# # Cross-attention pipeline: a batch's third output chunk moved into the next step, and the query projection moved to the end of the step, with waits rearranged

A Trainium2 kernel in raw Bass, reviewed for correctness before it was run.

## The reference

~~~python
import numpy as np
import jax
import jax.numpy as jnp
def _softmax(x, axis=-1):
    return jax.nn.softmax(x, axis=axis)
def _gelu(x):
    return jax.nn.gelu(x, approximate=True)
def _silu(x):
    return jax.nn.silu(x)
def _sigmoid(x):
    return jax.nn.sigmoid(x)
def _layernorm(x, axis=-1, eps=1e-05):
    m = jnp.mean(x, axis=axis, keepdims=True)
    v = jnp.var(x, axis=axis, keepdims=True)
    return (x - m) / jnp.sqrt(v + eps)
def _scatter_add(tgt, idx, src, axis=0):
    return tgt.at[idx].add(src)
def _segment_sum(src, seg, n):
    return jax.ops.segment_sum(src, seg, n)
kernel_name = 'mk_xattn_seq_d1_seqx_r4_860e7f'
def setup_inputs(seed: int=0):
    np.random.seed(seed)
    _w = jnp.asarray
    def _rec_inputs():
        import jax
        import jax.numpy as jnp
        _rk = jax.random.key(seed)
        x = -0.000296 + 1 * jax.random.normal(jax.random.fold_in(_rk, 1), (8, 256, 320), jnp.float32)
        _lenS = 256 - jax.random.randint(jax.random.fold_in(_rk, 7), (8,), 0, max(1, 256 // 4) + 1, jnp.int32)
        _lenS2 = 120 - jax.random.randint(jax.random.fold_in(_rk, 8), (8,), 0, max(1, 120 // 4) + 1, jnp.int32)
        _ctx_2048P = jax.random.normal(jax.random.fold_in(_rk, 11), (8, 16, 512), jnp.float32)
        _ctx_2048c = jax.random.dirichlet(jax.random.fold_in(_rk, 511), 0.3 * jnp.ones((16,), jnp.float32), (8, 120))
        _ctx_2048t = jnp.einsum('bsk,bkd->bsd', _ctx_2048c, _ctx_2048P)
        _ctx_2048t = _ctx_2048t * jax.lax.rsqrt(jnp.mean(jnp.square(_ctx_2048t)) + 1e-12) * 0.953939
        ctx_2048 = 0.00118529 + 0.99962 * (_ctx_2048t + 0.3 * jax.random.normal(jax.random.fold_in(_rk, 611), (8, 120, 512), jnp.float32))
        fside_Bx4x4_0 = jax.random.uniform(jax.random.fold_in(_rk, 12), (8, 4, 4), jnp.float32, 0.0, 0.981965)
        return (x, ctx_2048, fside_Bx4x4_0)
    x, ctx_2048, fside_Bx4x4_0 = _rec_inputs()
    def _L0_xattn_setup():
        import jax, jax.numpy as jnp
        import numpy as np
        HEADS = 20
        NUM_IP_TOKENS = 4
        NUM_DUMMY_TOKENS = 4
        IP_SCALE = 1.0
        ASPECT_RATIO = 1.0
        NEG = -10000.0
        def _grid_hw(seq_len, aspect_ratio):
            width = int((seq_len / aspect_ratio) ** 0.5)
            height = seq_len // width
            while width * height != seq_len:
                if width * height < seq_len:
                    width += 1
                else:
                    width -= 1
                height = seq_len // width
            return (height, width)
        def _sdpa(q, k, v, mask=None):
            dh = q.shape[-1]
            scores = jnp.einsum('bhqd,bhkd->bhqk', q, k) / jnp.sqrt(jnp.asarray(dh, q.dtype))
            if mask is not None:
                scores = scores + mask
            probs = jax.nn.softmax(scores, axis=-1)
            return jnp.einsum('bhqk,bhkd->bhqd', probs, v)
        def _split_heads(x, heads):
            b, l, d = x.shape
            return x.reshape(b, l, heads, d // heads).transpose(0, 2, 1, 3)
        def _merge_heads(x):
            b, h, l, dh = x.shape
            return x.transpose(0, 2, 1, 3).reshape(b, l, h * dh)
        def _ip_mask(bbox, batch_size, seq_len, dtype):
            M = bbox.shape[1]
            height, width = _grid_hw(seq_len, ASPECT_RATIO)
            x = jnp.linspace(0.0, 1.0, width, dtype=dtype)
            y = jnp.linspace(0.0, 1.0, height, dtype=dtype)
            yg, xg = jnp.meshgrid(y, x, indexing='ij')
            xg = xg.reshape(-1)
            yg = yg.reshape(-1)
            x1, y1, x2, y2 = (bbox[..., 0:1], bbox[..., 1:2], bbox[..., 2:3], bbox[..., 3:4])
            inside = (xg >= x1) & (xg <= x2) & (yg >= y1) & (yg <= y2)
            ip_mask = jnp.where(inside, 0.0, NEG).astype(dtype)
            ip_mask = jnp.transpose(ip_mask, (0, 2, 1))[:, None]
            ip_mask = jnp.repeat(ip_mask, NUM_IP_TOKENS // M, axis=-1)
            dummy = jnp.where(jnp.any(inside, axis=1), NEG, 0.0).astype(dtype)
            dummy = jnp.repeat(dummy[:, None, :, None], NUM_DUMMY_TOKENS, axis=-1)
            return jnp.concatenate([dummy, ip_mask], axis=-1)
        key = jax.random.key(seed)
        ks = jax.random.split(key, 12)
        B, S, D, C = (4, 1024, 320, 512)
        text_len, M = (77, 4)
        hidden_states = jax.random.normal(ks[0], (B, S, D), jnp.float32)
        encoder_hidden_states = jax.random.normal(ks[1], (B, text_len + NUM_IP_TOKENS + NUM_DUMMY_TOKENS, C), jnp.float32)
        p1 = jax.random.uniform(ks[2], (B, M, 2), jnp.float32)
        p2 = jax.random.uniform(ks[3], (B, M, 2), jnp.float32)
        bbox = jnp.concatenate([jnp.minimum(p1, p2), jnp.maximum(p1, p2)], axis=-1)
        s = 0.02
        w_q = jax.random.normal(ks[4], (D, D), jnp.float32) * s
        w_k = jax.random.normal(ks[5], (C, D), jnp.float32) * s
        w_v = jax.random.normal(ks[6], (C, D), jnp.float32) * s
        w_k_ip = jax.random.normal(ks[7], (C, D), jnp.float32) * s
        w_v_ip = jax.random.normal(ks[8], (C, D), jnp.float32) * s
        w_out = jax.random.normal(ks[9], (D, D), jnp.float32) * s
        b_out = jnp.zeros((D,), jnp.float32)
        return {'hidden_states': hidden_states, 'encoder_hidden_states': encoder_hidden_states, 'bbox': bbox, 'w_q': w_q, 'w_k': w_k, 'w_v': w_v, 'w_k_ip': w_k_ip, 'w_v_ip': w_v_ip, 'w_out': w_out, 'b_out': b_out}
    _L0_xattn_all = _L0_xattn_setup()
    _L0_xattn_in = {k: v for k, v in _L0_xattn_all.items() if k in ('w_q', 'w_k', 'w_v', 'w_k_ip', 'w_v_ip', 'w_out', 'b_out')}
    del _L0_xattn_all
    return {'x': x, 'ctx_2048': ctx_2048, 'fside_Bx4x4_0': fside_Bx4x4_0, 'L0_xattn_w_q': _L0_xattn_in['w_q'], 'L0_xattn_w_k': _L0_xattn_in['w_k'], 'L0_xattn_w_v': _L0_xattn_in['w_v'], 'L0_xattn_w_k_ip': _L0_xattn_in['w_k_ip'], 'L0_xattn_w_v_ip': _L0_xattn_in['w_v_ip'], 'L0_xattn_w_out': _L0_xattn_in['w_out'], 'L0_xattn_b_out': _L0_xattn_in['b_out']}
def reference(x, ctx_2048, fside_Bx4x4_0, L0_xattn_w_q, L0_xattn_w_k, L0_xattn_w_v, L0_xattn_w_k_ip, L0_xattn_w_v_ip, L0_xattn_w_out, L0_xattn_b_out):
    import jax
    import jax.numpy as jnp
    def _L0_xattn_ref(hidden_states, encoder_hidden_states, bbox, w_q, w_k, w_v, w_k_ip, w_v_ip, w_out, b_out):
        import jax, jax.numpy as jnp
        import numpy as np
        HEADS = 20
        NUM_IP_TOKENS = 4
        NUM_DUMMY_TOKENS = 4
        IP_SCALE = 1.0
        ASPECT_RATIO = 1.0
        NEG = -10000.0
        def _grid_hw(seq_len, aspect_ratio):
            width = int((seq_len / aspect_ratio) ** 0.5)
            height = seq_len // width
            while width * height != seq_len:
                if width * height < seq_len:
                    width += 1
                else:
                    width -= 1
                height = seq_len // width
            return (height, width)
        def _sdpa(q, k, v, mask=None):
            dh = q.shape[-1]
            scores = jnp.einsum('bhqd,bhkd->bhqk', q, k) / jnp.sqrt(jnp.asarray(dh, q.dtype))
            if mask is not None:
                scores = scores + mask
            probs = jax.nn.softmax(scores, axis=-1)
            return jnp.einsum('bhqk,bhkd->bhqd', probs, v)
        def _split_heads(x, heads):
            b, l, d = x.shape
            return x.reshape(b, l, heads, d // heads).transpose(0, 2, 1, 3)
        def _merge_heads(x):
            b, h, l, dh = x.shape
            return x.transpose(0, 2, 1, 3).reshape(b, l, h * dh)
        def _ip_mask(bbox, batch_size, seq_len, dtype):
            M = bbox.shape[1]
            height, width = _grid_hw(seq_len, ASPECT_RATIO)
            x = jnp.linspace(0.0, 1.0, width, dtype=dtype)
            y = jnp.linspace(0.0, 1.0, height, dtype=dtype)
            yg, xg = jnp.meshgrid(y, x, indexing='ij')
            xg = xg.reshape(-1)
            yg = yg.reshape(-1)
            x1, y1, x2, y2 = (bbox[..., 0:1], bbox[..., 1:2], bbox[..., 2:3], bbox[..., 3:4])
            inside = (xg >= x1) & (xg <= x2) & (yg >= y1) & (yg <= y2)
            ip_mask = jnp.where(inside, 0.0, NEG).astype(dtype)
            ip_mask = jnp.transpose(ip_mask, (0, 2, 1))[:, None]
            ip_mask = jnp.repeat(ip_mask, NUM_IP_TOKENS // M, axis=-1)
            dummy = jnp.where(jnp.any(inside, axis=1), NEG, 0.0).astype(dtype)
            dummy = jnp.repeat(dummy[:, None, :, None], NUM_DUMMY_TOKENS, axis=-1)
            return jnp.concatenate([dummy, ip_mask], axis=-1)
        B, S, D = hidden_states.shape
        residual = hidden_states
        end_pos = encoder_hidden_states.shape[1] - (NUM_IP_TOKENS + NUM_DUMMY_TOKENS)
        text = encoder_hidden_states[:, :end_pos]
        ip_h = encoder_hidden_states[:, end_pos:]
        q = _split_heads(hidden_states @ w_q, HEADS)
        k = _split_heads(text @ w_k, HEADS)
        v = _split_heads(text @ w_v, HEADS)
        out_text = _sdpa(q, k, v)
        out_text = _merge_heads(out_text)
        mask_ip = _ip_mask(bbox, B, S, hidden_states.dtype)
        k_ip = _split_heads(ip_h @ w_k_ip, HEADS)
        v_ip = _split_heads(ip_h @ w_v_ip, HEADS)
        out_ip = _merge_heads(_sdpa(q, k_ip, v_ip, mask=mask_ip))
        out = out_text + IP_SCALE * out_ip
        out = out @ w_out + b_out
        out = out + residual
        return out
    x = _L0_xattn_ref(x, ctx_2048, fside_Bx4x4_0, L0_xattn_w_q, L0_xattn_w_k, L0_xattn_w_v, L0_xattn_w_k_ip, L0_xattn_w_v_ip, L0_xattn_w_out, L0_xattn_b_out)
    return x
_drawn_inputs = setup_inputs
def setup_inputs(seed=0):
    import zlib
    import numpy as np
    out = dict(_drawn_inputs(seed))
    spreads = {'L0_xattn_b_out': (0.0, 0.1)}
    factors = {'L0_xattn_w_q': 5.564, 'L0_xattn_w_k': 8.0, 'L0_xattn_w_k_ip': 6.296}
    for name, (base, spread) in spreads.items():
        noise = np.random.default_rng([zlib.crc32(name.encode()), seed]).standard_normal(out[name].shape)
        drawn = base * np.exp(spread * noise) if base else spread * noise
        out[name] = jnp.asarray(drawn.astype(out[name].dtype))
    for name, factor in factors.items():
        out[name] = (out[name] * factor).astype(out[name].dtype)
    return out
~~~

## The kernel before

This version passed the check below.

Parts that the change does not touch are left out, as marked.

~~~python
import itertools
from contextlib import ExitStack
import concourse.bass as bass
from concourse import mybir
F32 = mybir.dt.float32
F32R = mybir.dt.float32r
ALU = mybir.AluOpType
ACT = mybir.ActivationFunctionType
X = mybir.AxisListType.X
P = 128
B, S, D, C = 8, 256, 320, 512
H, DH = 20, 16
TEXT, IP = 112, 8
KEYS = TEXT + IP
BOX = IP // 2
GRID = 16
PAIRS = H // 2
QT = S // P
CC = C // P
XC = 3
DP = XC * P
GROUP = 4
GROUPS = H // GROUP
HPC = P // DH
SCALE = float(DH) ** -0.5
NEG = -10000.0 / SCALE
STACK = 3 * 32
SHIFT = 4
XG = 0
YG = XG + 1
SECOND = YG + QT
LOWER = SECOND + 1
SHIFT_ROWS = LOWER + 1
SMALL = SHIFT_ROWS + 2
IDENT = SMALL
SUM_COLS = IDENT + P
BLOCK = SUM_COLS + 3 * 32
CONSTS = BLOCK + DP
def constants():
# ... lines 40 to 55 left out
    for j in range(XC):
        d = np.arange(P)
        own = d // DH if j < 2 else d // 32
        c[:, BLOCK + j * P:BLOCK + (j + 1) * P] = head[:, None] == own[None, :]
    return c
def build(nc, xT, x, ctxT, ctx_ipT, bbox, wq, wk, wv, wk_ip, wv_ip, w_out, b_out, consts, out):
    ctx = ExitStack()
    with ctx:
        def sb(name, shape, dt=F32):
            return ctx.enter_context(nc.sbuf_tensor(name, shape, dt))
        def sem(name):
            return ctx.enter_context(nc.semaphore(name))
        k_dram = nc.dram_tensor("k_dram", (2, PAIRS, 2, DH, B, KEYS), F32, kind="Internal").ap()
        vip_dram = nc.dram_tensor("vip_dram", (IP, B, DP), F32, kind="Internal").ap()
        q_dram = nc.dram_tensor("q_dram", (2, 2, DP // 32, 32, S), F32, kind="Internal").ap()
# ... lines 71 to 129 left out
        bank = [ctx.enter_context(nc.psum_tensor(f"bank{i}", [P, 512], F32)) for i in range(8)]
# ... lines 131 to 152 left out
        a_ready, a_max, a_used = sem("a_ready"), sem("a_max"), sem("a_used")
        shift_ready, sh_done, sl_done, shift_in = (sem(n) for n in ("shift_ready", "sh_done", "sl_done", "shift_in"))
        ipm_done, ipd_done, ipe_done, ipz_done, ipr_done, ipp_done = (
            sem(n) for n in ("ipm_done", "ipd_done", "ipe_done", "ipz_done", "ipr_done", "ipp_done"))
        ipt_ready, pih_done, pil_done = sem("ipt_ready"), sem("pih_done"), sem("pil_done")
        vm_done, viph_done, vip_done = sem("vm_done"), sem("viph_done"), sem("vip_done")
        oip_ready, oi_done = sem("oip_ready"), sem("oi_done")
        b_ready, p_done, z_ready, oz_ready = (sem(n) for n in ("b_ready", "p_done", "z_ready", "oz_ready"))
        log_done, seed_done, zr_done, rz_done = (sem(n) for n in ("log_done", "seed_done", "zr_done", "rz_done"))
        ot_done, on_done, onh_done, onl_done = (sem(n) for n in ("ot_done", "on_done", "onh_done", "onl_done"))
        out_ready, xb_done, y_done, y_stored = (sem(n) for n in ("out_ready", "xb_done", "y_done", "y_stored"))
        splits = []
        for j in range(CC):
            splits.append((wk_ctx_in[j], 32, wk_h[:, j, :], wk_l[:, j, :], w_raw[:, 0, j, :]))
            splits.append((wk_ctx_in[j], 32, *(t[:, j, half_keys[0]] for t in (ctx_h, ctx_l, ctx_raw))))
        FIRST_SPLIT = len(splits)
        splits.append((kip_in, 32, cip_h[:], cip_l[:], cip_raw[:]))
        splits.append((kip_in, 32, wkip_h[:], wkip_l[:], w_raw[:, 1]))
        KIP_SPLIT = len(splits)
        splits.append((wq_in, 16, wq_h[:], wq_l[:], wq_raw[:]))
        Q_SPLIT = len(splits)
        splits.append((ctx_in, 16, *(t[:, :, half_keys[1]] for t in (ctx_h, ctx_l, ctx_raw))))
        K_SPLIT = len(splits)
        wo_raw, wvip_raw = w_raw[:, 0, 0:XC, 0:D], w_raw[:, 1]
        wvip_h, wvip_l = wkip_h, wkip_l
        EARLY = 6
        pair_parts = (slice(0, EARLY), slice(EARLY, PAIRS))
        whole = slice(0, PAIRS)
        def loads(c, part):
            return c + 1 if part == 0 or c == 0 else c
        late_splits = [(wv_in, wv_h[:], wv_l[:], wv_raw[:]), (vip_w_in, wvip_h[:], wvip_l[:], wvip_raw),
                       (wo_in, wo_h[:], wo_l[:], wo_raw)]
        def chunk_heads(c):
            if c < 2:
                return [(j, 4 * c + j, ab, ab) for ab in range(2) for j in range(4)]
            return [(j, 8 + j // 2, j % 2, 2) for j in range(4)]
        def exists(b):
            return not isinstance(b, int) or 0 <= b < B
        def b_banks(b):
            return b_bank if exists(b + 1) else b_bank + a_bank
        def sums_apart(b, c):
            return not exists(b + 1) and c > 0
        def sums(b, k, c):
            return a_bank[c - 1][:, 0:S] if sums_apart(b, c) else oz_bank[(k + c) % 2][:, S:2 * S]
        def ip_bank(b, k, part):
            return oz_bank[(k + part) % 2] if exists(b + 2) else spare[part]
        def every_step(engine, step):
            for b in range(B):
                step(b, b % 2)
        block = ctx.enter_context(nc.Block())
        @block.sync
        def _(sp):
            for j in range(CC):
                sp.dma_start(w_raw[:, 0, j, :], wk[:, j, :]).then_inc(wk_ctx_in[j], 16)
                sp.dma_start(ctx_raw[:, j, half_keys[0]], ctxT[:, j, half_keys[0]]).then_inc(wk_ctx_in[j], 16)
            sp.dma_start(con[:, 0:SMALL], consts[:, 0:SMALL]).then_inc(grid_in, 16)
            sp.dma_start(box[:].rearrange("p b m c -> p (b m c)"), bbox.partition_broadcast(P)).then_inc(box_in, 16)
            sp.dma_start(cip_raw[:], ctx_ipT).then_inc(kip_in, 16)
            sp.dma_start(w_raw[:, 1], wk_ip).then_inc(kip_in, 16)
            sp.dma_start(x_raw[:], xT[0]).then_inc(x_in, 16)
            sp.dma_start(wq_raw[:], wq).then_inc(wq_in, 16)
            sp.dma_start(ctx_raw[:, :, half_keys[1]], ctxT[:, :, half_keys[1]]).then_inc(ctx_in, 16)
            sp.dma_start(wv_raw[:], wv).then_inc(wv_in, 16)
            sp.dma_start(con[:, SMALL:], consts[:, SMALL:]).then_inc(con_in, 16)
            sp.wait_ge(high, KIP_SPLIT)
            sp.wait_ge(low, KIP_SPLIT)
            sp.dma_start(wvip_raw, wv_ip).then_inc(vip_w_in, 16)
            sp.dma_start(wo_raw, w_out).then_inc(wo_in, 16)
            sp.dma_start(bias[:], b_out.partition_broadcast(P)).then_inc(bias_in, 16)
            def keys(c, k, blk, part):
                pairs = whole if c == 1 else pair_parts[part]
                for ab in range(2):
                    r = 32 * blk + DH * ab
# ... lines 226 to 235 left out
            def queries(c, k, part):
                sp.wait_ge(q_stored, 16 * 2 * (c + 1))
                pairs = whole if c == 1 else pair_parts[part]
                for blk, low_half in enumerate((0, 0, 1)):
                    sp.dma_start(qs[k][32 * blk:32 * blk + 32, pairs, :].bitcast(F32),
                                 q_dram[k, low_half, pairs].rearrange("a r n -> r a n")).then_inc(qs_in[part], 16)
            def shifts(c, k):
                for r, done, rows in ((STACK, sh_done, shift_h), (STACK + 2, sl_done, shift_l)):
                    sp.wait_ge(done, c + 1)
                    sp.dma_start(qs[k][r:r + 2, :, :].bitcast(F32), rows.bitcast(F32)).then_inc(shift_in, 16)
            def store(b):
                sp.wait_ge(y_done, QT * (b + 1))
                sp.dma_start(out[b].rearrange("(t p) d -> p t d", p=P), y[:]).then_inc(y_stored, 16)
            def residual(b):
# ... lines 250 to 325 left out
        def _(pe):
            def three(out_ap, products, start=True, stop=True):
                for n, (lhsT, rhs) in enumerate(products):
                    mm = pe.matmul(out_ap, lhsT, rhs, start=start and n == 0, stop=stop and n == len(products) - 1)
                return mm
            def image_keys():
                pe.wait_ge(high, KIP_SPLIT)
# ... lines 333 to 351 left out
            def image_values():
                pe.wait_ge(late_high, 2)
                pe.wait_ge(vip_low, 1)
                three(spare[1][:, 0:DP],
                      [(t[:, j, :], w[:, j, :]) for j in range(CC)
                       for t, w in ((cip_h, wvip_h), (cip_h, wvip_l), (cip_l, wvip_h))]).then_inc(vipn_ready, 1)
            def project_q(c):
                pe.wait_ge(xh_done, c + 1)
                pe.wait_ge(xl_done, c + 1)
# ... lines 361 to 398 left out
            def b_free(b, p):
                if p == 0:
                    pe.wait_ge(shift_in, 32 * (b + 1))
                    pe.wait_ge(ones_set, 4 if b else 2)
                banks = b_banks(b)
                if p >= len(banks):
# ... lines 405 to 417 left out
            def transpose_ip(b, k, part):
                if part == 0:
                    pe.wait_ge(con_in, 16)
                    pe.wait_ge(ipp_done, b + 1)
                for c in (2,) if part == 0 else (0, 1):
                    for t in range(QT):
                        at = S * (c % 2) + t * P
# ... lines 425 to 427 left out
            def image_out(b, part):
                if part == 0:
                    pe.wait_ge(pih_done, 2 * (b + 1))
                    pe.wait_ge(pil_done, 2 * (b + 1))
                    pe.wait_ge(vip_done, b + 1)
                for c in (0, 1) if part == 0 else (2,):
                    cols = slice(c * P, (c + 1) * P)
                    mm = three(spare[1 - part][:, S * (c % 2):S * (c % 2) + S],
                               [(w[:, cols], pip[:, c, :]) for w in (vip_h, vip_l)])
                mm.then_inc(oip_ready, 1)
            def text_out(b, k, c):
                pe.wait_ge(p_done, PAIRS * b + (4, 8, 10)[c])
                if c == 0:
# ... lines 441 to 443 left out
                if c == 2 or not (isinstance(b, int) and b == 0):
                    pe.wait_ge(ot_done, XC * b + c - 1)
                heads = chunk_heads(c)
                for n, (j, p, ab, _) in enumerate(heads):
                    mm = pe.matmul(oz_bank[(k + c) % 2][32 * j:32 * j + 32, 0:S], v[k][:, 2 * p + ab, :],
                                   probs[:, p, S * ab:S * ab + S],
                                   start=n < 4, stop=n >= len(heads) - 4, skip_group_check=True)
                if sums_apart(b, c):
                    mm.then_inc(oz_ready, 1)
            def text_sums(b, k, c):
                apart = sums_apart(b, c)
                if apart:
                    pe.wait_ge(p_done, PAIRS * b + (4, 8, 10)[c])
                heads = chunk_heads(c)
                for n, (j, p, ab, cols) in enumerate(heads):
                    mm = pe.matmul(sums(b, k, c)[32 * j:32 * j + 32, :],
                                   con[0:TEXT, SUM_COLS + 32 * cols:SUM_COLS + 32 * cols + 32],
                                   probs[:, p, S * ab:S * ab + S],
                                   start=apart and n < 4, stop=n >= len(heads) - 4, skip_group_check=True)
                mm.then_inc(z_ready if apart else oz_ready, 1)
            def project_out(b, t, chunks=range(XC)):
                q = slice(t * P, (t + 1) * P)
                for j in chunks:
                    if t == 0:
                        pe.wait_ge(onh_done, XC * b + j + 1)
                        pe.wait_ge(onl_done, XC * b + j + 1)
                    prods = (((on_h, wo_h), (on_h, wo_l), (on_l, wo_h)) if j < XC - 1 else
                             ((on_l, wo_h), (on_l, wo_l)))
                    mm = three(spare[t][:, 0:D], [(o[:, j, q], w[:, j, :]) for o, w in prods],
                               start=j == 0, stop=j == XC - 1)
                if j == XC - 1:
                    mm.then_inc(out_ready, 1)
            def step(b, k):
                c = b + 1
                if exists(b - 1) and exists(b + 2):
                    pe.wait_ge(sl_done, c)
                    pe.wait_ge(oi_done, 2 * b)
                    pe.wait_ge(ot_done, XC * b - 2)
                    project_q(b + 2)
                a = [n for n in range(2 * GROUPS) if exists(c)]
                def more_a(n):
                    for _ in range(n):
                        score_a(c, 1 - k, a.pop(0))
                def both(p):
                    n = a.pop(0)
                    a_free(c, n)
                    b_free(b, p)
                    mul_a(1 - k, n)
                    mul_b(b, k, p)
                if not exists(b - 1):
                    pe.wait_ge(sl_done, c)
                    more_a(2)
                    project_q(b + 2)
                    transpose_ip(b, k, 0)
                    transpose_ip(b, k, 1)
                    more_a(2)
                    for p in range(4):
                        score_b(b, k, p)
                else:
                    score_b(b, k, 0)
                    if exists(b + 2):
                        pe.wait_ge(ot_done, XC * b)
                    else:
                        pe.wait_ge(y_done, QT * (b - 1))
                        pe.wait_ge(sl_done, c)
                    if exists(b + 2):
                        more_a(1)
                        both(1)
                        transpose_ip(b, k, 0)
                        transpose_ip(b, k, 1)
                        both(2)
                        both(3)
                    elif exists(c):
                        score_b(b, k, 1)
                        more_a(2)
                        transpose_ip(b, k, 0)
                        transpose_ip(b, k, 1)
                        both(2)
                        both(3)
                    else:
                        for p in (1, 2, 3):
                            score_b(b, k, p)
                        transpose_ip(b, k, 0)
                        transpose_ip(b, k, 1)
                if not exists(c):
                    last_step(b, k)
                    return
                both(4)
                text_out(b, k, 0)
                both(5)
                text_sums(b, k, 0)
                both(6)
                if exists(b + 2):
                    pe.wait_ge(ql_done, 2 * (b + 3))
                image_out(b, 0)
                both(7)
                image_out(b, 1)
                both(8)
                both(9)
                if exists(b - 1):
                    pe.wait_ge(oi_done, 2 * b + 2)
                    project_out(b - 1, 0)
                transpose_max(c)
                if exists(b - 1):
                    project_out(b - 1, 1)
                for chunk in (1, 2):
                    text_out(b, k, chunk)
                    text_sums(b, k, chunk)
            def last_step(b, k):
                score_b(b, k, 4)
                score_b(b, k, 5)
                text_out(b, k, 0)
                score_b(b, k, 6)
                score_b(b, k, 7)
                text_sums(b, k, 0)
                score_b(b, k, 8)
                pe.wait_ge(pil_done, 2 * (b + 1))
                project_out(b - 1, 0)
                score_b(b, k, 9)
                project_out(b - 1, 1)
                text_sums(b, k, 1)
                pe.wait_ge(y_done, QT * b)
                image_out(b, 0)
                image_out(b, 1)
                text_out(b, k, 1)
                text_sums(b, k, 2)
                text_out(b, k, 2)
            project_k(0)
            image_keys()
            pe.wait_ge(high, Q_SPLIT)
            pe.wait_ge(low, Q_SPLIT)
            project_q(0)
            pe.wait_ge(high, K_SPLIT)
            pe.wait_ge(low, K_SPLIT)
            pe.wait_ge(kl_done, 4)
            project_k(1)
            pe.wait_ge(ql_done, 2)
            image_values()
            pe.wait_ge(late_high, 1)
# ... lines 583 to 587 left out
            pe.wait_ge(vipn_done, 1)
            project_q(1)
            for n in range(2, 2 * GROUPS):
                score_a(0, 0, n)
# ... lines 592 to 601 left out
            every_step(pe, step)
            pe.wait_ge(oi_done, 2 * B)
            for j in range(XC):
                for t in range(QT):
                    project_out(B - 1, t, [j])
        @block.scalar
        def _(act):
# ... lines 609 to 637 left out
            split(Q_SPLIT - 1)
            def high_q(c, part):
                act.wait_ge(q_ready, 2 * c + part + 1)
                if part == 0 and not (isinstance(c, int) and c == 0):
                    act.wait_ge(q_stored, 32 * c)
                if part == 0:
                    copy(q_h[:, 0:2, :], spare[0][:].rearrange("p (m n) -> p m n", m=2)).then_inc(qh_done, 1)
                else:
                    copy(q_h[:, 2, :], spare[1][:, 0:S]).then_inc(qh_done, 1)
            def values(c, k):
# ... lines 648 to 659 left out
            def image_exp(c):
# ... lines 661 to 663 left out
                nc.scalar.activation(ipe[:], ipd[:], ACT.Exp, scale=SCALE).then_inc(ipe_done, 1)
            def probabilities(b, p):
                act.wait_ge(b_ready, PAIRS * b + p + 1)
                if p in (0, 4, 8) and not (isinstance(b, int) and b == 0):
                    act.wait_ge(oz_ready, XC * (b - 1) + p // 4 + 1)
                nc.scalar.activation(probs[:, p, :], b_banks(b)[p % len(b_banks(b))][0:TEXT, :], ACT.Exp,
                                     scale=SCALE).then_inc(p_done, 1)
            def high_ip(b, k, part):
                act.wait_ge(ipt_ready, 2 * b + part + 1)
                if part == 0:
                    if not (isinstance(b, int) and b == 0):
                        act.wait_ge(oip_ready, 2 * b)
                    copy(pip[0:64, 2, :], ip_bank(b, k, 0)[0:64, 0:S]).then_inc(pih_done, 1)
                else:
                    copy(pip[0:64, 0:2, :],
                         ip_bank(b, k, 1)[0:64, :].rearrange("p (m n) -> p m n", m=2)).then_inc(pih_done, 1)
            def image_part(b, part):
                act.wait_ge(oip_ready, 2 * b + part + 1)
                if part == 0:
                    if not (isinstance(b, int) and b == 0):
                        act.wait_ge(on_done, XC * b)
                    copy(oi[:, 0:2, :], spare[1][:].rearrange("p (m n) -> p m n", m=2)).then_inc(oi_done, 1)
                else:
                    copy(oi[:, 2, :], spare[0][:, 0:S]).then_inc(oi_done, 1)
            def high_out(b, c):
                act.wait_ge(on_done, XC * b + c + 1)
                if c == 0 and not (isinstance(b, int) and b == 0):
                    act.wait_ge(out_ready, QT * b)
                if c < 2:
                    copy(on_h[:, c, :], on[:, c, :]).then_inc(onh_done, 1)
                else:
                    nc.scalar.mul(on_h[:, c, :], on[:, c, :], con[:, SECOND:SECOND + 1]).then_inc(onh_done, 1)
            def seed(b, k, c):
                turn = (k + c) % 2
                if sums_apart(b, c):
                    act.wait_ge(z_ready, c)
                else:
                    act.wait_ge(oz_ready, XC * b + c + 1)
                if isinstance(b, int) and b == 0 and c == 0:
                    act.wait_ge(k_stored, 16 * 8)
                if c == 2 or not (isinstance(b, int) and b == 0):
                    act.wait_ge(ot_done, XC * b + c - 1)
                nc.scalar.activation(log_z[:, turn, :], sums(b, k, c), ACT.Ln).then_inc(log_done, 1)
                act.wait_ge(log_done, XC * b + c + 1)
                nc.scalar.activation(rz[:, turn, :], log_z[:, turn, :], ACT.Exp, scale=-1.0).then_inc(seed_done, 1)
            def step(b, k):
                c = b + 1
                if exists(b + 2):
                    high_q(b + 2, 0)
                    if exists(b - 1):
                        high_out(b - 1, 1)
                    high_q(b + 2, 1)
                if exists(b - 1):
                    probabilities(b, 0)
                    probabilities(b, 1)
                if not exists(c):
                    last_step(b, k)
                    return
                high_ip(b, k, 0)
                high_ip(b, k, 1)
                if not exists(b - 1):
                    probabilities(b, 0)
                    probabilities(b, 1)
                if not exists(b + 2):
                    high_out(b - 1, 1)
                probabilities(b, 2)
                probabilities(b, 3)
                if exists(b - 1):
                    high_out(b - 1, 2)
                if exists(b + 3):
                    act.wait_ge(q_ready, 2 * (b + 3))
                    split_x(b + 3)
                probabilities(b, 4)
                values(c, 1 - k)
                probabilities(b, 5)
                seed(b, k, 0)
                probabilities(b, 6)
                image_part(b, 0)
                probabilities(b, 7)
                image_part(b, 1)
                probabilities(b, 8)
                probabilities(b, 9)
                high_shift(c)
                image_exp(c)
                seed(b, k, 1)
                high_out(b, 0)
                seed(b, k, 2)
            def last_step(b, k):
                probabilities(b, 2)
                probabilities(b, 3)
                high_out(b - 1, 1)
                high_ip(b, k, 0)
                high_ip(b, k, 1)
                high_out(b - 1, 2)
                probabilities(b, 4)
                probabilities(b, 5)
                probabilities(b, 6)
                seed(b, k, 0)
                probabilities(b, 7)
                probabilities(b, 8)
                probabilities(b, 9)
                seed(b, k, 1)
                image_part(b, 0)
                image_part(b, 1)
                seed(b, k, 2)
                for chunk in range(XC):
                    high_out(b, chunk)
            def copy_v(b):
                act.wait_ge(va_ready, b + 1)
                copy(v_all[:, b], v_bank[b % 4][0:TEXT, 0:D].rearrange("p (h d) -> p h d", h=H)).then_inc(va_done, 1)
            for m in range(XC):
                high_keys(m, 0)
            split(K_SPLIT - 1)
            high_image_keys()
            late_split(0)
            high_q(0, 0)
            high_q(0, 1)
            late_split(1)
            split_x(1)
# ... lines 783 to 787 left out
            copy_v(0)
            high_q(1, 0)
            high_q(1, 1)
            act.wait_ge(q_ready, 4)
            split_x(2)
# ... lines 793 to 803 left out
        def _(dve):
# ... lines 805 to 848 left out
            split(K_SPLIT - 1)
            def low_q(c, part):
                dve.wait_ge(qh_done, 2 * c + part + 1)
                if part == 0:
                    sub(q_l[:, 0:2, :], spare[0][:].rearrange("p (m n) -> p m n", m=2), q_h[:, 0:2, :]).then_inc(ql_done, 1)
                else:
                    sub(q_l[:, 2, :], spare[1][:, 0:S], q_h[:, 2, :]).then_inc(ql_done, 1)
            low_q(0, 0)
            low_q(0, 1)
            dve.wait_ge(late_high, 1)
            sub(wv_l[:], wv_raw[:], wv_h[:]).then_inc(wv_low, 1)
# ... lines 860 to 876 left out
            def low_shift(c):
                dve.wait_ge(sh_done, c + 1)
                if c:
                    dve.wait_ge(shift_in, 32 * c)
                sub(shift_l, max_bank[0:H, 0:S], shift_h).then_inc(sl_done, 1)
            def image_sum(c):
                dve.wait_ge(ipe_done, c + 1)
# ... lines 884 to 887 left out
                nc.vector.reciprocal(ipr[:], ipz[:]).then_inc(ipr_done, 1)
            def low_ip(b, k, part):
                dve.wait_ge(pih_done, 2 * b + part + 1)
                if part == 0:
                    sub(pip[64:P, 2, :], ip_bank(b, k, 0)[0:64, 0:S], pip[0:64, 2, :]).then_inc(pil_done, 1)
                else:
                    sub(pip[64:P, 0:2, :], ip_bank(b, k, 1)[0:64, :].rearrange("p (m n) -> p m n", m=2),
                        pip[0:64, 0:2, :]).then_inc(pil_done, 1)
            def normalise(b, k, c):
                dve.wait_ge(seed_done, XC * b + c + 1)
                r, turn = XC * b + c, (k + c) % 2
# ... lines 899 to 907 left out
                nc.vector.scalar_tensor_tensor(ot[:, c, :], oz_bank[turn][:, 0:S], -1.0, rz[:, turn, :],
                                               ALU.mult, ALU.mult).then_inc(ot_done, 1)
            def add_image(b, c):
                dve.wait_ge(ot_done, XC * b + c + 1)
                dve.wait_ge(oi_done, 2 * b + 1 + c // 2)
                nc.vector.tensor_tensor(on[:, c, :], ot[:, c, :], oi[:, c, :], ALU.add).then_inc(on_done, 1)
            def low_out(b, c):
                dve.wait_ge(onh_done, XC * b + c + 1)
                sub(on_l[:, c, :], on[:, c, :], on_h[:, c, :]).then_inc(onl_done, 1)
            def last_chunk_out(b):
                dve.wait_ge(onh_done, XC * (b + 1))
                if not (isinstance(b, int) and b == 0):
                    dve.wait_ge(out_ready, QT * b)
                sub(on_l[:, 2, :], on[:, 2, :], on_h[:, 2, :]).then_inc(onl_done, 1)
            def add_residual(b, t):
                dve.wait_ge(out_ready, QT * b + t + 1)
                if t == 0:
                    dve.wait_ge(xb_done, b + 1)
                    if not (isinstance(b, int) and b == 0):
                        dve.wait_ge(y_stored, 16 * b)
                nc.vector.tensor_tensor(y[:, t, :], spare[t][:, 0:D], xb[:, t, :], ALU.add).then_inc(y_done, 1)
            def step(b, k):
                c = b + 1
                reads = [n for n in range(2 * GROUPS) if exists(c)]
                def some_a(n):
                    for _ in range(n):
                        if reads:
                            read_a(c, reads.pop(0))
                if not exists(c):
                    dve.wait_ge(on_done, XC * (b - 1) + 2)
                    add_image(b - 1, 2)
                some_a(2)
                low_ip(b, k, 0)
                some_a(1)
                low_ip(b, k, 1)
                some_a(1)
                if exists(b + 2):
                    low_q(b + 2, 0)
                    low_q(b + 2, 1)
                some_a(1)
                if not exists(c):
                    dve.wait_ge(onl_done, XC * (b - 1) + 2)
                    last_chunk_out(b - 1)
                some_a(5)
                if exists(c):
                    image_max(c)
                    low_shift(c)
                if exists(b - 1):
                    add_residual(b - 1, 0)
                    add_residual(b - 1, 1)
                normalise(b, k, 0)
                if exists(c):
                    image_sum(c)
                    normalise(b, k, 1)
                    normalise(b, k, 2)
                else:
                    normalise(b, k, 1)
                    add_image(b, 0)
                    add_image(b, 1)
                    low_out(b, 0)
                    low_out(b, 1)
                    normalise(b, k, 2)
                    add_image(b, 2)
            def ones(k):
                dve.wait_ge(zeroed, k + 4)
                for ab in range(2):
                    nc.vector.tensor_copy(
                        ks[k][STACK:STACK + SHIFT, :, ab, :],
                        con[STACK:STACK + SHIFT, SHIFT_ROWS + ab:SHIFT_ROWS + ab + 1].unsqueeze(2)
                        .to_broadcast([SHIFT, PAIRS, KEYS])).then_inc(ones_set, 1)
            for m in range(XC):
                low_keys(m, 1)
            dve.wait_ge(mask_ready, 1)
            for n in range(4):
                read_a(0, n)
            low_q(1, 0)
            low_q(1, 1)
            for n in range(4, 2 * GROUPS):
                read_a(0, n)
            image_max(0)
            low_shift(0)
            image_sum(0)
            ones(0)
            ones(1)
            every_step(dve, step)
            last_chunk_out(B - 1)
# ... lines 994 to 996 left out
        def _(pool):
            sub = lambda o, a, b: nc.gpsimd.tensor_tensor(o, a, b, ALU.subtract)
            for tile in (v[0], v[1], ipp, ks[0]):
                nc.gpsimd.memset(tile[:].bitcast(F32) if tile is ks[0] else tile[:], 0.0).then_inc(zeroed, 1)
            def split_x(c):
                pool.wait_ge(xh_done, c + 1)
# ... lines 1003 to 1026 left out
            def residual(b):
                pool.wait_ge(xres_in, 16 * (b + 1))
                if not (isinstance(b, int) and b == 0):
                    pool.wait_ge(y_done, QT * b)
                else:
                    pool.wait_ge(bias_in, 16)
                nc.gpsimd.tensor_tensor(xb[:], x_res[:], bias[:].unsqueeze(1).to_broadcast([P, QT, D]),
                                        ALU.add).then_inc(xb_done, 1)
            def output(b, c):
                pool.wait_ge(ot_done, XC * b + c + 1)
                pool.wait_ge(oi_done, 2 * b + 1 + c // 2)
                if c == 0 and not (isinstance(b, int) and b == 0):
                    pool.wait_ge(onl_done, XC * b)
                nc.gpsimd.tensor_tensor(on[:, c, :], ot[:, c, :], oi[:, c, :], ALU.add).then_inc(on_done, 1)
                if c < 2:
                    pool.wait_ge(onh_done, XC * b + c + 1)
                    sub(on_l[:, c, :], on[:, c, :], on_h[:, c, :]).then_inc(onl_done, 1)
            def last_chunk_out(b):
                pool.wait_ge(onh_done, XC * (b + 1))
                if not (isinstance(b, int) and b == 0):
                    pool.wait_ge(out_ready, QT * b)
                sub(on_l[:, 2, :], on[:, 2, :], on_h[:, 2, :]).then_inc(onl_done, 1)
            def step(b, k):
                if exists(b - 1) and exists(b + 1):
                    last_chunk_out(b - 1)
                if exists(b + 3):
                    split_x(b + 3)
                if exists(b + 1):
                    image_values(b + 1)
                    image_shift(b + 1)
                    output(b, 0)
                    image_norm(b + 1)
                    output(b, 1)
                    if exists(b + 2):
                        output(b, 2)
                residual(b)
            split_x(0)
            pool.wait_ge(late_high, 2)
            sub(wvip_l[:], wvip_raw, wvip_h[:]).then_inc(vip_low, 1)
            split_x(1)
            pool.wait_ge(k_ready, 7)
            nc.gpsimd.memset(ks[1][:].bitcast(F32), 0.0).then_inc(zeroed, 1)
            pool.wait_ge(late_high, 3)
            sub(wo_l[:], wo_raw, wo_h[:]).then_inc(wo_low, 1)
            image_shift(0)
            split_x(2)
            image_values(0)
            image_norm(0)
            every_step(pool, step)
def kernel(x, ctx_2048, fside_Bx4x4_0, L0_xattn_w_q, L0_xattn_w_k, L0_xattn_w_v, L0_xattn_w_k_ip,
           L0_xattn_w_v_ip, L0_xattn_w_out, L0_xattn_b_out):
    import numpy as np
    import concourse.bacc as bacc
    from concourse.bass_utils import run_bass_kernel_spmd
    x, ctx_all, box = (np.ascontiguousarray(a) for a in (x, ctx_2048, fside_Bx4x4_0))
    wq, wk, wv, wk_ip, wv_ip, w_out, b_out = (np.ascontiguousarray(a) for a in (
        L0_xattn_w_q, L0_xattn_w_k, L0_xattn_w_v, L0_xattn_w_k_ip, L0_xattn_w_v_ip, L0_xattn_w_out, L0_xattn_b_out))
    def by_chunk(rows):
        return np.ascontiguousarray(rows.reshape(-1, P, rows.shape[1]).transpose(1, 0, 2))
    def padded(w):
        return np.pad(w, ((0, 0), (0, DP - D)))
    rows = np.r_[0:D, 2 * P:D]
    out_rows = np.r_[0:2 * P, np.concatenate([np.r_[h * DH:(h + 1) * DH, h * DH:(h + 1) * DH] for h in range(16, H)])]
    xT = x.transpose(0, 2, 1)[:, rows, :].reshape(B, XC, P, S).transpose(0, 2, 1, 3)
    arrays = {
        "xT": xT,
        "x": x,
        "ctxT": by_chunk(ctx_all[:, :TEXT].reshape(B * TEXT, C).T),
        "ctx_ipT": by_chunk(np.tile(ctx_all[:, TEXT:].transpose(2, 1, 0).reshape(C, IP * B), (1, 2))),
# ... lines 1096 to 1107 left out
    for name, a in arrays.items():
        arrays[name] = a = np.ascontiguousarray(a)
        args.append(nc.dram_tensor(name, a.shape, mybir.dt.from_np(a.dtype), kind="ExternalInput").ap())
    args.append(nc.dram_tensor("out", (B, S, D), F32, kind="ExternalOutput").ap())
    build(nc, *args)
    r = run_bass_kernel_spmd(nc, [arrays], core_ids=[0])
    return r.results[0]["out"]
~~~

## The change

The change fills stalls at the start of each batch step. For most batches the third text-output chunk (`text_out`, `text_sums`, `seed`, `normalise`, `output`) runs early in the following step, between score matmuls. The query projection for a later batch runs at the end of a step, once the output banks have been read. The two image-probability transposes are separated so that each goes into an `oz_bank` as soon as its previous chunk is normalised.

~~~diff
--- before.py
+++ after.py
@@ -187,8 +187,10 @@
                 return [(j, 4 * c + j, ab, ab) for ab in range(2) for j in range(4)]
             return [(j, 8 + j // 2, j % 2, 2) for j in range(4)]
         def exists(b):
             return not isinstance(b, int) or 0 <= b < B
+        def deferred(b):
+            return b >= 0 and exists(b + 2)
         def b_banks(b):
             return b_bank if exists(b + 1) else b_bank + a_bank
         def sums_apart(b, c):
             return not exists(b + 1) and c > 0
@@ -474,17 +476,15 @@
                 if j == XC - 1:
                     mm.then_inc(out_ready, 1)
             def step(b, k):
                 c = b + 1
-                if exists(b - 1) and exists(b + 2):
-                    pe.wait_ge(sl_done, c)
-                    pe.wait_ge(oi_done, 2 * b)
-                    pe.wait_ge(ot_done, XC * b - 2)
-                    project_q(b + 2)
                 a = [n for n in range(2 * GROUPS) if exists(c)]
                 def more_a(n):
                     for _ in range(n):
                         score_a(c, 1 - k, a.pop(0))
+                def late_chunk():
+                    text_out(b - 1, 1 - k, 2)
+                    text_sums(b - 1, 1 - k, 2)
                 def both(p):
                     n = a.pop(0)
                     a_free(c, n)
                     b_free(b, p)
@@ -500,28 +500,30 @@
                     for p in range(4):
                         score_b(b, k, p)
                 else:
                     score_b(b, k, 0)
-                    if exists(b + 2):
-                        pe.wait_ge(ot_done, XC * b)
-                    else:
-                        pe.wait_ge(y_done, QT * (b - 1))
+                    if exists(c):
                         pe.wait_ge(sl_done, c)
                     if exists(b + 2):
                         more_a(1)
                         both(1)
+                        late_chunk()
+                        pe.wait_ge(ot_done, XC * b - 1)
                         transpose_ip(b, k, 0)
-                        transpose_ip(b, k, 1)
                         both(2)
                         both(3)
                     elif exists(c):
                         score_b(b, k, 1)
                         more_a(2)
+                        late_chunk()
+                        pe.wait_ge(y_done, QT * (b - 1))
                         transpose_ip(b, k, 0)
                         transpose_ip(b, k, 1)
                         both(2)
                         both(3)
                     else:
+                        pe.wait_ge(y_done, QT * (b - 1))
+                        pe.wait_ge(sl_done, c)
                         for p in (1, 2, 3):
                             score_b(b, k, p)
                         transpose_ip(b, k, 0)
                         transpose_ip(b, k, 1)
@@ -529,8 +531,11 @@
                     last_step(b, k)
                     return
                 both(4)
                 text_out(b, k, 0)
+                if exists(b - 1) and exists(b + 2):
+                    pe.wait_ge(ot_done, XC * b)
+                    transpose_ip(b, k, 1)
                 both(5)
                 text_sums(b, k, 0)
                 both(6)
                 if exists(b + 2):
@@ -545,11 +550,16 @@
                     project_out(b - 1, 0)
                 transpose_max(c)
                 if exists(b - 1):
                     project_out(b - 1, 1)
-                for chunk in (1, 2):
-                    text_out(b, k, chunk)
-                    text_sums(b, k, chunk)
+                text_out(b, k, 1)
+                text_sums(b, k, 1)
+                if exists(b + 3):
+                    pe.wait_ge(y_done, QT * b)
+                    project_q(b + 3)
+                if not deferred(b):
+                    text_out(b, k, 2)
+                    text_sums(b, k, 2)
             def last_step(b, k):
                 score_b(b, k, 4)
                 score_b(b, k, 5)
                 text_out(b, k, 0)
@@ -707,34 +717,39 @@
                 act.wait_ge(log_done, XC * b + c + 1)
                 nc.scalar.activation(rz[:, turn, :], log_z[:, turn, :], ACT.Exp, scale=-1.0).then_inc(seed_done, 1)
             def step(b, k):
                 c = b + 1
-                if exists(b + 2):
+                if not exists(b - 1):
                     high_q(b + 2, 0)
-                    if exists(b - 1):
+                    high_q(b + 2, 1)
+                else:
+                    probabilities(b, 0)
+                    if exists(b + 2):
                         high_out(b - 1, 1)
-                    high_q(b + 2, 1)
-                if exists(b - 1):
-                    probabilities(b, 0)
                     probabilities(b, 1)
+                    if deferred(b - 1):
+                        seed(b - 1, 1 - k, 2)
                 if not exists(c):
                     last_step(b, k)
                     return
                 high_ip(b, k, 0)
-                high_ip(b, k, 1)
+                if not (exists(b - 1) and exists(b + 2)):
+                    high_ip(b, k, 1)
                 if not exists(b - 1):
                     probabilities(b, 0)
                     probabilities(b, 1)
                 if not exists(b + 2):
                     high_out(b - 1, 1)
                 probabilities(b, 2)
                 probabilities(b, 3)
-                if exists(b - 1):
-                    high_out(b - 1, 2)
                 if exists(b + 3):
                     act.wait_ge(q_ready, 2 * (b + 3))
                     split_x(b + 3)
                 probabilities(b, 4)
+                if exists(b - 1):
+                    high_out(b - 1, 2)
+                if exists(b - 1) and exists(b + 2):
+                    high_ip(b, k, 1)
                 values(c, 1 - k)
                 probabilities(b, 5)
                 seed(b, k, 0)
                 probabilities(b, 6)
@@ -746,9 +761,13 @@
                 high_shift(c)
                 image_exp(c)
                 seed(b, k, 1)
                 high_out(b, 0)
-                seed(b, k, 2)
+                if exists(b + 3):
+                    high_q(b + 3, 0)
+                    high_q(b + 3, 1)
+                if not deferred(b):
+                    seed(b, k, 2)
             def last_step(b, k):
                 probabilities(b, 2)
                 probabilities(b, 3)
                 high_out(b - 1, 1)
@@ -935,21 +954,27 @@
                             read_a(c, reads.pop(0))
                 if not exists(c):
                     dve.wait_ge(on_done, XC * (b - 1) + 2)
                     add_image(b - 1, 2)
-                some_a(2)
-                low_ip(b, k, 0)
-                some_a(1)
-                low_ip(b, k, 1)
-                some_a(1)
-                if exists(b + 2):
-                    low_q(b + 2, 0)
-                    low_q(b + 2, 1)
-                some_a(1)
+                if deferred(b - 1):
+                    some_a(3 if exists(b + 2) else 2)
+                    normalise(b - 1, 1 - k, 2)
+                    low_ip(b, k, 0)
+                    some_a(2)
+                    low_ip(b, k, 1)
+                else:
+                    some_a(2)
+                    low_ip(b, k, 0)
+                    some_a(1)
+                    low_ip(b, k, 1)
+                    some_a(1)
+                    if not exists(b - 1):
+                        low_q(b + 2, 0)
+                        low_q(b + 2, 1)
                 if not exists(c):
                     dve.wait_ge(onl_done, XC * (b - 1) + 2)
                     last_chunk_out(b - 1)
-                some_a(5)
+                some_a(10)
                 if exists(c):
                     image_max(c)
                     low_shift(c)
                 if exists(b - 1):
@@ -958,9 +983,13 @@
                 normalise(b, k, 0)
                 if exists(c):
                     image_sum(c)
                     normalise(b, k, 1)
-                    normalise(b, k, 2)
+                    if exists(b + 3):
+                        low_q(b + 3, 0)
+                        low_q(b + 3, 1)
+                    if not deferred(b):
+                        normalise(b, k, 2)
                 else:
                     normalise(b, k, 1)
                     add_image(b, 0)
                     add_image(b, 1)
@@ -1056,11 +1085,11 @@
                     image_shift(b + 1)
                     output(b, 0)
                     image_norm(b + 1)
                     output(b, 1)
-                    if exists(b + 2):
-                        output(b, 2)
                 residual(b)
+                if deferred(b):
+                    output(b, 2)
             split_x(0)
             pool.wait_ge(late_high, 2)
             sub(wvip_l[:], wvip_raw, wvip_h[:]).then_inc(vip_low, 1)
             split_x(1)
~~~

## The check

The check is the build for the chip, then a run in the instruction-level simulator with its race detector on. The run must end, and the outputs must be finite and agree with the reference within bounds. The ways it can end:

A. it passes
B. a data race: two accesses to the same memory (SBUF, PSUM or DRAM) that nothing orders, a PSUM bank conflict among them
C. a semaphore race: a wait that different increments can meet, or an increment or clear that is not ordered with a wait and can change what the wait sees
D. deadlock or hang: instructions wait on each other for ever, whether the build finds the cycle, the simulator stops, or the run times out
E. NaN or inf turns up in an output or on the way
F. wrong values: finite, but they differ from the reference by more than the check allows
G. a read of memory that was never written or still holds another tile's data, or an access out of bounds
H. the build refuses the kernel: no space, an operand or instruction that the hardware rules do not allow, or a check of the builder such as low-precision accumulation
I. the chip stops the program with an error

## The review, before the run

**Trips.** `deferred(b)` holds for b = 0..5. Chunk 2 of those batches runs in steps 1..6 through `late_chunk` on PE, `seed(b - 1, 1 - k, 2)` on ACT and `normalise(b - 1, 1 - k, 2)` on DVE. Batches 6 and 7 keep the old place. `project_q` covers 2 in step 0's opening and 3..7 at the ends of steps 0..4, and `high_q`/`low_q` match. The A scores are used ten per step: 4+6 for b = 0, 1+9 for b = 1..5, 2+8 for b = 6. Safe.

**oz banks.** In step b, chunk 2 of b-1 is in `oz_bank[1-k]` and chunk 1 of b-1 was in `oz_bank[k]`. Part 0 goes to `oz_bank[k]` after `ot_done` ≥ 3b-1, and part 1 to `oz_bank[1-k]` after `ot_done` ≥ 3b. Late `text_out` waits for 3(b-1)+1. Each `text_sums` still follows a `start=True` matmul in its bank, with no other write to that bank between. Safe.

**`text_out(b, k, 0)` after part 0.** It overwrites the bank that `high_ip`/`low_ip` read. The A-bank waits no longer imply `low_ip(b, k, 0)`, because DVE now reads three A scores first. Order rests on the omitted lines under `if c == 0:`. A wait for `pil_done` 2b+1 is right. A wait for 2b+2 would hang, since part 1 now comes later. This is a secondary doubt.

**probs, v, oi, on, ot.** `probabilities(b, 8)` waits for `oz_ready` 3b, so pairs 8 and 9 survive until the late chunk. `seed(b-1, 2)` precedes `values` on ACT. `output(b, 2)` stays in `on_done` order, and `image_part` waits for 3b. Safe.

**Progress.**
- `some_a(3)` needs `both(2)`, which needs `ot_done` 3b-1 from the previous step.
- `normalise(b-1, 2)` needs the late chunk, which PE has already issued.
- `high_q(b+3)` needs the q(b+2) stores; their inputs were ready one step earlier, or for b = 0 in the step's opening.

No cycle is visible.

**spare banks.** These hold q projections, image outputs and projected outputs in turn.
- `image_out` is guarded by `ql_done` 2(b+3).
- The old guard on `project_q(b + 2)` was three waits, among them `pe.wait_ge(oi_done, 2 * b)`. The new guard on `project_q(b + 3)` is only `pe.wait_ge(y_done, QT * b)`.
- For b ≥ 1 this is enough. `y_done` = 2b means `add_residual(b-1, ·)` has read both banks, and PE itself waited for `oi_done` 2b+2 before `project_out(b - 1, 0)`.
- For b = 0 the wait is `y_done` ≥ 0, which orders nothing. The `oi_done` wait is also skipped, because it sits under `if exists(b - 1):`.

Step 0 with numbers: `image_out(0, 1)` writes `spare[0]`. ACT reads it in `image_part(0, 1)`: `copy(oi[:, 2, :], spare[0][:, 0:S])`. ACT's order is `probabilities(0, 7)`, `image_part(0, 1)`, `probabilities(0, 8)`.

After `image_out`, PE's visible waits on ACT are as follows:
- `text_out(0, k, 1)` waits for `p_done` ≥ 8, which is `probabilities(0, 7)`. For b = 0, c = 1 it skips `ot_done`.
- With two B banks, `b_free(0, 9)` also asks for 8.
- `project_q(3)` waits for `xh_done` and `xl_done` 4. ACT issues `split_x(3)` before `probabilities(0, 4)`, and Pool's half depends on that.

All of these can be met before `image_part(0, 1)` reads. `project_q(3)` then writes `spare[0]`, the bank `high_q(·, 0)` takes its first two chunks from. In the old code `oi_done` ≥ 2 closed this, and so did `sl_done` ≥ 2 through `high_shift(1)`.

In likely timing ACT reads well before PE writes, so the values would probably be right. The order rests on timing alone. The Trainium skill's page on PSUM says a TensorE write and a ScalarE access to one bank and quadrant must be kept apart by a semaphore. One escape is an omitted wait in `transpose_max(1)` or `project_q`. The old explicit waits outside `project_q` make that unlikely.

**Numerics, shapes, operands.** The arithmetic is only reordered.

**Least trust:** `pe.wait_ge(y_done, QT * b)` before `project_q(b + 3)` at b = 0. Adding `pe.wait_ge(oi_done, 2 * b + 2)` there would close it.

Chances: A 24%, B 61%, C 2%, D 9%, E 1%, F 2%, G 0.5%, H 0.5%, I 0%.

Forecast: B

## The result

The version failed with a data race.

~~~text
PsumBankConflict: PSUM bank conflict (core 0): PE WRITE(bank6) and the earlier Activation READ(bank6) both use PSUM bank 6, partitions 0-31, and nothing orders them: the earlier instruction is Activation instruction #71 and engine PE is only synchronized with Activation instructions through #70. Two engines may not access one 2048-byte PSUM bank within the same 32-partition quadrant at the same time, reads included and whether or not their bytes overlap (here partitions 0-127 on Activation and 0-127 on PE): the bank is one single-ported RAM per partition and the hardware does not arbitrate. On trn2 the NEFF runs to completion and NRT reports TRAINIUM_NC_ERROR_TYPE_PSUM_COLLISION (NRT_EXEC_COMPLETED_WITH_ERR, code 1004), a colliding read can return corrupted data and a colliding Activation or DVE write is mostly dropped; measured for every pairing of a PE write, an Activation read or write and a DVE read or write in one block, clean across quadrants and across banks. Order the two with a semaphore wait, or put them on different banks. (neuron-cc's scheduler fences such pairs, in a pass concourse does not run; Tile serializes the accesses to each PSUM bank.)
Prior Instruction I-2288 : ACT TensorCopy wait:S[oip_ready]>=2 out=[dt.float32@late_set+1280:[[5760, 128], [1, 256]]] in=[dt.float32@bank6_set:[[512, 128], [1, 256]]]  update:S[oi_done]++1
Current Instruction I-889 :  PE Matmult wait:S[xl_done]>=4 out=[dt.float32@bank6_set:[[512, 128], [1, 256]]] in=[dt.float32r@x_h_set:[[768, 128], [1, 256]], dt.float32r@wq_h_set:[[1152, 128], [1, 128]]] start_tensor_calc=True stop_tensor_calc=False tile_size=(128, 128) tile_position=(0, 0) 
~~~

## The repair

A later version passed the same check. Against the failing version:

~~~diff
--- before.py
+++ after.py
@@ -549,18 +549,20 @@
                     pe.wait_ge(oi_done, 2 * b + 2)
                     project_out(b - 1, 0)
                 transpose_max(c)
                 if exists(b - 1):
                     project_out(b - 1, 1)
                 text_out(b, k, 1)
                 text_sums(b, k, 1)
                 if exists(b + 3):
                     pe.wait_ge(y_done, QT * b)
+                    pe.wait_ge(oi_done, 2 * (b + 1))
+                    pe.wait_ge(ql_done, 2 * (b + 3))
                     project_q(b + 3)
                 if not deferred(b):
                     text_out(b, k, 2)
                     text_sums(b, k, 2)
             def last_step(b, k):
                 score_b(b, k, 4)
                 score_b(b, k, 5)
                 text_out(b, k, 0)
                 score_b(b, k, 6)
~~~

## Why

The failing version moves the query projection from the start of a step to the end of the previous one and replaces its guard. From step 1 on, the old code ran `project_q(b + 2)` behind three waits. For query 3, in step 1, two of these were `sl_done` ≥ 2 and `oi_done` ≥ 2. The new code runs `project_q(b + 3)` in step 0, behind only `pe.wait_ge(y_done, QT * b)`, apart from the waits inside `project_q`. With b = 0 that asks for a count of 0, which is always met.

The tool names the two instructions exactly enough to place them.
- The prior one is an Activation copy that waits for `oip_ready` ≥ 2, reads 256 columns of bank6 and raises `oi_done`. `image_part(b, 1)` waits for `2 * b + part + 1`, which is 2 at b = 0, and runs `copy(oi[:, 2, :], spare[0][:, 0:S])`. So bank6 is `spare[0]`.
- The current one is a PE matmul that waits for `xl_done` ≥ 4, with `wq_h` and `x_h` as operands and the start flag set. `project_q(c)` waits for `xl_done` ≥ c + 1, so c = 3. This is `project_q(b + 3)` at b = 0.

PE's order in step 0 is `image_out(0, 0)` into `spare[1]`, `both(7)`, `image_out(0, 1)` into `spare[0]`, `both(8)`, `both(9)`, `transpose_max(1)`, `text_out` and `text_sums` for chunk 1, then `project_q(3)`. ACT's order is `probabilities(0, 7)`, `image_part(0, 1)`, `probabilities(0, 8)`.

`text_out(0, k, 1)` waits for `p_done` ≥ 8, which `probabilities(0, 7)` supplies. That instruction stands directly before the read of `spare[0]`. This fits the message: the read is Activation instruction #71, and PE is synchronized only through #70. `image_part(0, 0)`, the read of `spare[1]`, comes earlier on ACT, so the same wait covers it. Only the second part is open.

Only the trip b = 0 has this hole. For b = 1 to 4, PE passes `pe.wait_ge(oi_done, 2 * b + 2)` before `project_out(b - 1, 0)` in the same step. That wait sits under `if exists(b - 1):` and is skipped when b = 0.

The repair adds `pe.wait_ge(oi_done, 2 * (b + 1))`. At b = 0 it asks for 2, reached only when both `image_part` copies of batch 0 have completed. This is a true order between reader and writer, so it closes the reported gap. It cannot hang on what is printed: PE has already issued both `image_out(0, ·)` calls, and `image_part(0, 0)` skips its `on_done` wait at b = 0.

The other added line, `pe.wait_ge(ql_done, 2 * (b + 3))`, repeats a wait that PE passes before `image_out(b, 0)` in the same step. By the printed code it adds no order. The split transposes have nothing to do with this message, and the repair leaves them and the deferred third chunk as they are.

The evidence does not settle whether the first added line suffices alone, since that was not run. The report calls the Activation read the earlier instruction, so nothing shows that a wrong value was produced.

## On a chip

It could do harm: the skill's PSUM page says a TensorE write and a ScalarE read of one bank and quadrant at the same time raise a collision error, and the read mostly returns wrong data. If PE ran further ahead, the new query projection would also replace the third chunk of batch 0's image output before it was copied. Whether the two meet depends on timing, and no chip run is shown.

## The review in hindsight

The review was right in letter and place. The deciding step was to put b = 0 into the new guard: "For b = 0 the wait is `y_done` ≥ 0, which orders nothing." It then checked that the other `oi_done` wait "sits under `if exists(b - 1):`", and counted `p_done` ≥ 8 as reaching only `probabilities(0, 7)`, one instruction short of the read. The line it proposed is the repair's first line in other spelling.

It left open a wait in the omitted bodies of `transpose_max` and `project_q`. That caution was fair, and the tool's "only synchronized with Activation instructions through #70" closed it.

It did not say that the read of `spare[1]` by `image_part(0, 0)` is already covered by the same `p_done` wait. The secondary doubt, over `text_out` after the first transpose, drew no report in the repaired version, which passed.

## What to carry to other kernels

When work that writes a shared PSUM bank moves earlier in a software pipeline, list every read and write of that bank by another engine and find the wait that covers each one. Put the first trip's numbers into every new wait: a target of the form count × b is 0 at b = 0, and waits under a "not the first batch" condition are absent there. A wait on another result of the same engine covers, of that engine's instructions, at most those up to the one that gives the result, and here the read stood one instruction after it.
